# Retiming of the attention normalisation pieces and of the expert quad pipeline in the static plan

A Trainium2 kernel in raw Bass, reviewed for correctness before it was run.

## The reference

~~~python
import numpy as np
import jax
import jax.numpy as jnp
def _softmax(x, axis=-1):
    return jax.nn.softmax(x, axis=axis)
def _gelu(x):
    return jax.nn.gelu(x, approximate=True)
def _silu(x):
    return jax.nn.silu(x)
def _sigmoid(x):
    return jax.nn.sigmoid(x)
def _layernorm(x, axis=-1, eps=1e-05):
    m = jnp.mean(x, axis=axis, keepdims=True)
    v = jnp.var(x, axis=axis, keepdims=True)
    return (x - m) / jnp.sqrt(v + eps)
def _scatter_add(tgt, idx, src, axis=0):
    return tgt.at[idx].add(src)
def _segment_sum(src, seg, n):
    return jax.ops.segment_sum(src, seg, n)
kernel_name = 'mk_audio_tower_d1_tok_audfeat512_r4_99af03'
def setup_inputs(seed: int=0):
    np.random.seed(seed)
    _w = jnp.asarray
    def _rec_inputs():
        import jax
        import jax.numpy as jnp
        _rk = jax.random.key(seed)
        x = -0.000392918 + 0.999932 * jax.random.normal(jax.random.fold_in(_rk, 1), (8, 256, 128), jnp.float32)
        return x
    x = _rec_inputs()
    def _L0_tok_setup():
        import jax, jax.numpy as jnp
        import numpy as np
        B, T, D, H = (8, 1024, 128, 128)
        def _linear_params(key, d_in, d_out):
            k1, k2 = jax.random.split(key)
            bound = 1.0 / np.sqrt(d_in)
            W = jax.random.uniform(k1, (d_in, d_out), jnp.float32, -bound, bound)
            b = jax.random.uniform(k2, (d_out,), jnp.float32, -bound, bound)
            return (W, b)
        def _log_g(z):
            return jnp.where(z >= 0, jnp.log(jax.nn.relu(z) + 0.5), -jax.nn.softplus(-z))
        key = jax.random.key(seed)
        kx, kf, ki, kh = jax.random.split(key, 4)
        x = jax.random.normal(kx, (B, T, D), dtype=jnp.float32)
        Wf, bf = _linear_params(kf, D, H)
        Wi, bi = _linear_params(ki, D, H)
        Wh, bh = _linear_params(kh, D, H)
        return {'x': x, 'Wf': Wf, 'bf': bf, 'Wi': Wi, 'bi': bi, 'Wh': Wh, 'bh': bh}
    _L0_tok_all = _L0_tok_setup()
    _L0_tok_in = {k: v for k, v in _L0_tok_all.items() if k in ('Wf', 'bf', 'Wi', 'bi', 'Wh', 'bh')}
    del _L0_tok_all
    def _L0_attn_setup():
        import jax, jax.numpy as jnp
        import numpy as np
        NUM_HEADS = 8
        key = jax.random.key(seed)
        k1, k2, k3 = jax.random.split(key, 3)
        B, N, C = (4, 512, 128)
        x = jax.random.normal(k1, (B, N, C), dtype=jnp.float32)
        q_w = jax.random.normal(k2, (C, C), dtype=jnp.float32) * 0.02
        kv_w = jax.random.normal(k3, (2 * C, C), dtype=jnp.float32) * 0.02
        return {'x': x, 'q_w': q_w, 'kv_w': kv_w}
    _L0_attn_all = _L0_attn_setup()
    _L0_attn_in = {k: v for k, v in _L0_attn_all.items() if k in ('q_w', 'kv_w')}
    del _L0_attn_all
    def _L0_ffn_setup():
        import jax, jax.numpy as jnp
        import numpy as np
        B, S, D = (4, 512, 128)
        I = 96
        E = 16
        K = 2
        def _inv_softplus(v):
            return float(np.log(np.expm1(v)))
        def swiglu5(h, alpha, gate_scale, up_shift, gate_clamp_raw, up_clamp_raw):
            gate_clamp = jax.nn.softplus(gate_clamp_raw)
            up_clamp = jax.nn.softplus(up_clamp_raw)
            g = jnp.clip(h[..., ::2], -gate_clamp, gate_clamp)
            u = jnp.clip(h[..., 1::2], -up_clamp, up_clamp)
            return g * jax.nn.sigmoid(g * alpha) * gate_scale * (u + up_shift)
        key = jax.random.key(seed)
        ks = jax.random.split(key, 10)
        std = 0.02
        raw = _inv_softplus(7.0)
        act = jnp.array([1.702, 1.0, 1.0, raw, raw], dtype=jnp.float32)
        return {'x': jax.random.normal(ks[0], (B, S, D), dtype=jnp.float32), 'gate_w': jax.random.normal(ks[1], (D, E), dtype=jnp.float32) * 0.01, 'gate_b': jnp.zeros((E,), dtype=jnp.float32), 'shared_w1': jax.random.normal(ks[2], (D, 2 * I), dtype=jnp.float32) * std, 'shared_b1': jnp.zeros((2 * I,), dtype=jnp.float32), 'shared_w2': jax.random.normal(ks[3], (I, D), dtype=jnp.float32) * std, 'shared_b2': jnp.zeros((D,), dtype=jnp.float32), 'shared_act': act, 'expert_w1': jax.random.normal(ks[4], (E, D, 2 * I), dtype=jnp.float32) * std, 'expert_b1': jnp.zeros((E, 2 * I), dtype=jnp.float32), 'expert_w2': jax.random.normal(ks[5], (E, I, D), dtype=jnp.float32) * std, 'expert_b2': jnp.zeros((E, D), dtype=jnp.float32), 'expert_act': jnp.tile(act[None, :], (E, 1))}
    _L0_ffn_all = _L0_ffn_setup()
    _L0_ffn_in = {k: v for k, v in _L0_ffn_all.items() if k in ('gate_w', 'gate_b', 'shared_w1', 'shared_b1', 'shared_w2', 'shared_b2', 'shared_act', 'expert_w1', 'expert_b1', 'expert_w2', 'expert_b2', 'expert_act')}
    del _L0_ffn_all
    return {'x': x, 'L0_tok_Wf': _L0_tok_in['Wf'], 'L0_tok_bf': _L0_tok_in['bf'], 'L0_tok_Wi': _L0_tok_in['Wi'], 'L0_tok_bi': _L0_tok_in['bi'], 'L0_tok_Wh': _L0_tok_in['Wh'], 'L0_tok_bh': _L0_tok_in['bh'], 'L0_attn_q_w': _L0_attn_in['q_w'], 'L0_attn_kv_w': _L0_attn_in['kv_w'], 'L0_ffn_gate_w': _L0_ffn_in['gate_w'], 'L0_ffn_gate_b': _L0_ffn_in['gate_b'], 'L0_ffn_shared_w1': _L0_ffn_in['shared_w1'], 'L0_ffn_shared_b1': _L0_ffn_in['shared_b1'], 'L0_ffn_shared_w2': _L0_ffn_in['shared_w2'], 'L0_ffn_shared_b2': _L0_ffn_in['shared_b2'], 'L0_ffn_shared_act': _L0_ffn_in['shared_act'], 'L0_ffn_expert_w1': _L0_ffn_in['expert_w1'], 'L0_ffn_expert_b1': _L0_ffn_in['expert_b1'], 'L0_ffn_expert_w2': _L0_ffn_in['expert_w2'], 'L0_ffn_expert_b2': _L0_ffn_in['expert_b2'], 'L0_ffn_expert_act': _L0_ffn_in['expert_act']}
def reference(x, L0_tok_Wf, L0_tok_bf, L0_tok_Wi, L0_tok_bi, L0_tok_Wh, L0_tok_bh, L0_attn_q_w, L0_attn_kv_w, L0_ffn_gate_w, L0_ffn_gate_b, L0_ffn_shared_w1, L0_ffn_shared_b1, L0_ffn_shared_w2, L0_ffn_shared_b2, L0_ffn_shared_act, L0_ffn_expert_w1, L0_ffn_expert_b1, L0_ffn_expert_w2, L0_ffn_expert_b2, L0_ffn_expert_act):
    import jax
    import jax.numpy as jnp
    def _L0_tok_ref(x, Wf, bf, Wi, bi, Wh, bh):
        import jax, jax.numpy as jnp
        import numpy as np
        B, T, D, H = (8, 1024, 128, 128)
        def _linear_params(key, d_in, d_out):
            k1, k2 = jax.random.split(key)
            bound = 1.0 / np.sqrt(d_in)
            W = jax.random.uniform(k1, (d_in, d_out), jnp.float32, -bound, bound)
            b = jax.random.uniform(k2, (d_out,), jnp.float32, -bound, bound)
            return (W, b)
        def _log_g(z):
            return jnp.where(z >= 0, jnp.log(jax.nn.relu(z) + 0.5), -jax.nn.softplus(-z))
        b, t, h = (x.shape[0], x.shape[1], Wf.shape[1])
        zf = x @ Wf + bf
        zi = x @ Wi + bi
        zh = x @ Wh + bh
        diff = jax.nn.softplus(-zf) - jax.nn.softplus(-zi)
        log_f = -jax.nn.softplus(diff)
        log_i = -jax.nn.softplus(-diff)
        log_h0 = jnp.full((b, 1, h), jnp.log(jnp.float32(0.5)), dtype=x.dtype)
        log_tilde_h = _log_g(zh)
        log_val = jnp.concatenate([log_h0, log_i + log_tilde_h], axis=1)
        a_star = jnp.concatenate([jnp.zeros((b, 1, h), dtype=x.dtype), log_f], axis=1)
        log_h = a_star + jax.lax.cumlogsumexp(log_val - a_star, axis=1)
        return jnp.exp(log_h)
    def _L0_attn_ref(x, q_w, kv_w):
        import jax, jax.numpy as jnp
        import numpy as np
        NUM_HEADS = 8
        B, N, C = x.shape
        H = NUM_HEADS
        D = C // H
        halfB = B // 2
        q = (x @ q_w.T).reshape(B, N, H, D)
        kv = (x @ kv_w.T).reshape(B, N, 2, H, D)
        k, v = (kv[:, :, 0], kv[:, :, 1])
        k = jnp.concatenate([k[halfB:], k[:halfB]], axis=0)
        v = jnp.concatenate([v[halfB:], v[:halfB]], axis=0)
        scores = jnp.einsum('bnhd,bmhd->bhnm', q, k) / jnp.sqrt(jnp.float32(C))
        prob = jax.nn.softmax(scores, axis=-1)
        out = jnp.einsum('bhnm,bmhd->bndh', prob, v).reshape(B, N, C)
        return out
    def _L0_ffn_ref(x, gate_w, gate_b, shared_w1, shared_b1, shared_w2, shared_b2, shared_act, expert_w1, expert_b1, expert_w2, expert_b2, expert_act):
        import jax, jax.numpy as jnp
        import numpy as np
        B, S, D = (4, 512, 128)
        I = 96
        E = 16
        K = 2
        def _inv_softplus(v):
            return float(np.log(np.expm1(v)))
        def swiglu5(h, alpha, gate_scale, up_shift, gate_clamp_raw, up_clamp_raw):
            gate_clamp = jax.nn.softplus(gate_clamp_raw)
            up_clamp = jax.nn.softplus(up_clamp_raw)
            g = jnp.clip(h[..., ::2], -gate_clamp, gate_clamp)
            u = jnp.clip(h[..., 1::2], -up_clamp, up_clamp)
            return g * jax.nn.sigmoid(g * alpha) * gate_scale * (u + up_shift)
        shape = x.shape
        xf = x.reshape(-1, shape[-1])
        h = xf @ shared_w1 + shared_b1
        t = swiglu5(h, shared_act[0], shared_act[1], shared_act[2], shared_act[3], shared_act[4])
        z = t @ shared_w2 + shared_b2
        gate_logits = xf @ gate_w + gate_b
        gate_probs = jax.nn.softmax(gate_logits, -1)
        w, idx = jax.lax.top_k(gate_probs, K)
        w = w / jnp.sum(w, axis=-1, keepdims=True)
        cw = jnp.sum(jax.nn.one_hot(idx, E, dtype=xf.dtype) * w[..., None], axis=1)
        he = jnp.einsum('nd,edh->enh', xf, expert_w1) + expert_b1[:, None, :]
        a = expert_act
        te = swiglu5(he, a[:, 0, None, None], a[:, 1, None, None], a[:, 2, None, None], a[:, 3, None, None], a[:, 4, None, None])
        oe = jnp.einsum('enh,ehd->end', te, expert_w2) + expert_b2[:, None, :]
        y = jnp.einsum('ne,end->nd', cw, oe)
        return (y + z).reshape(shape)
    h = _L0_tok_ref(x, L0_tok_Wf, L0_tok_bf, L0_tok_Wi, L0_tok_bi, L0_tok_Wh, L0_tok_bh)
    h = h + _L0_attn_ref(_layernorm(h, axis=-1), L0_attn_q_w, L0_attn_kv_w)
    h = h + _L0_ffn_ref(_layernorm(h, axis=-1), L0_ffn_gate_w, L0_ffn_gate_b, L0_ffn_shared_w1, L0_ffn_shared_b1, L0_ffn_shared_w2, L0_ffn_shared_b2, L0_ffn_shared_act, L0_ffn_expert_w1, L0_ffn_expert_b1, L0_ffn_expert_w2, L0_ffn_expert_b2, L0_ffn_expert_act)
    return h
_drawn_inputs = setup_inputs
def setup_inputs(seed=0):
    import zlib
    import numpy as np
    out = dict(_drawn_inputs(seed))
    spreads = {'L0_ffn_gate_b': (0.0, 0.8),
     'L0_ffn_shared_b1': (0.0, 0.8),
     'L0_ffn_shared_b2': (0.0, 0.8),
     'L0_ffn_expert_b1': (0.0, 0.8),
     'L0_ffn_expert_b2': (0.0, 0.8)}
    factors = {'L0_tok_bf': 3.504,
     'L0_tok_bi': 4.863,
     'L0_attn_q_w': 8.0,
     'L0_attn_kv_w': 8.0,
     'L0_ffn_gate_w': 8.0,
     'L0_ffn_shared_w1': 8.0,
     'L0_ffn_shared_w2': 8.0,
     'L0_ffn_shared_act': 8.0,
     'L0_ffn_expert_w1': 8.0,
     'L0_ffn_expert_w2': 8.0,
     'L0_ffn_expert_act': 8.0}
    for name, (base, spread) in spreads.items():
        noise = np.random.default_rng([zlib.crc32(name.encode()), seed]).standard_normal(out[name].shape)
        drawn = base * np.exp(spread * noise) if base else spread * noise
        out[name] = jnp.asarray(drawn.astype(out[name].dtype))
    for name, factor in factors.items():
        out[name] = (out[name] * factor).astype(out[name].dtype)
    return out
~~~

## The kernel before

This version deadlocked:

~~~text
DeadlockException: Deadlock detected!
simulate(): machine quiescent with 23 timeline(s) still parked — deadlock:
  core 0 I-1299: parked on SemWait { wait: SyncWait { sync_type: semaphore, id: 126, ant_name: Some("slots_stored0"), wait_mode: sem_ge_imm, wait_value: Some(64), wait_reg: None }, receive_overhead_ns: 8 }
  core 0 I-1863: parked on SemWait { wait: SyncWait { sync_type: semaphore, id: 100, ant_name: Some("psum_full0"), wait_mode: sem_ge_imm, wait_value: Some(46), wait_reg: None }, receive_overhead_ns: 8 }
  core 0 I-1865: parked on DeviceAcquire { device: Engine { engine: Activation, component: WAIT_STAGE }, role: OTHER, parts: DeviceParts { mask: 65535, mode: 0 } }
  core 0 I-1867: parked on DeviceAcquire { device: Engine { engine: Activation, component: WAIT_STAGE }, role: OTHER, parts: DeviceParts { mask: 65535, mode: 0 } }
  core 0 I-1869: parked on DeviceAcquire { device: Engine { engine: Activation, component: WAIT_STAGE }, role: OTHER, parts: DeviceParts { mask: 65535, mode: 0 } }
  core 0 I-1871: parked on DeviceAcquire { device: Engine { engine: Activation, component: WAIT_STAGE }, role: OTHER, parts: DeviceParts { mask: 65535, mode: 0 } }
  core 0 I-1873: parked on DeviceAcquire { device: Engine { engine: Activation, component: WAIT_STAGE }, role: OTHER, parts: DeviceParts { mask: 65535, mode: 0 } }
  core 0 I-1874: parked on DeviceAcquire { device: Engine { engine: Activation, component: WAIT_STAGE }, role: OTHER, parts: DeviceParts { mask: 65535, mode: 0 } }
[cut]
~~~

Parts that the change does not touch are left out, as marked.

~~~python
from contextlib import ExitStack
import numpy as np
import concourse.bass as bass
from concourse import mybir
F32 = mybir.dt.float32
F32R = mybir.dt.float32r
BF16 = mybir.dt.bfloat16
I32 = mybir.dt.int32
U32 = mybir.dt.uint32
ALU = mybir.AluOpType
ACT = mybir.ActivationFunctionType
AX_X = mybir.AxisListType.X
P = 128
B, T, D = 8, 256, 128
N = T + 1
W = N + 1
UNITS = B // 2
H, DH = 8, 16
PAIRS = H // 2
E, I = 16, 96
TOPK = 2
CH = 5
SCORE_SCALE = float(D) ** -0.5
EPS = 1e-5
SET_EXP_LN = 6
SET_EXP_TANH = 0
GROUPS = ((0, 1), (2, 3))
SLOTS = P
QUAD = 4
def blocks_of(group):
    chosen = TOPK * 2 * N * len(group)
    blocks = (chosen - E) // SLOTS + E
    return -(-blocks // QUAD) * QUAD
NB = [blocks_of(g) for g in GROUPS]
NBMAX = max(NB)
QUADS = [n // QUAD for n in NB]
QUAD0 = [sum(QUADS[:g]) for g in range(len(GROUPS))]
GROUP_OF = {u: g for g, units in enumerate(GROUPS) for u in units}
NWR, NXS, NXT, NF, NYS, NGT = 3, 3, 2, 2, 2, 4
WCOLS = 2 * I + P
PAR = ("GHI", "GLO", "UHI", "ULO", "HA", "WSC")
NPAR = len(PAR)
GHI, GLO, UHI, ULO, HA, WSC = range(NPAR)
CONSTS = {}
_at = 0
for _name, _n in (("wtok", 3 * P), ("btok", 3), ("cmat", P), ("omat", P), ("wq", P), ("wk", P), ("wv", P),
                  ("ident", P), ("ones32", 64), ("mask8", P), ("maskp", 2), ("hot", H), ("gate_w", E),
                  ("gate_b", E), ("iota5", CH * E), ("order", P), ("thr", 17), ("iotab", NBMAX), ("eidx", 1),
                  ("tri", P), ("ones", P), ("below", 3 * E), ("below128", E), ("wsh", WCOLS), ("bias", WCOLS),
                  ("shared", 1), ("upshift", 1), ("ptab", 5), ("psh", 5)):
    CONSTS[_name] = (_at, _at + _n)
    _at += _n
NCONST = _at
NFIRST = CONSTS["wq"][0]
KR = 96
NSLOT = 4
LOW = 64
STAGES = {
    "T": [("token", t, k) for k, t in enumerate((0.0, 2.0, 4.0, 8.0, 11.0, 14.0, 17.0, 20.0, 23.0, 26.0))],
    "A": [("center", 0.0, 1), ("variance", 2.0, 1), ("scale", 5.0, 1), ("project", 7.0)]
    + [("max", 18.0 + 0.75 * (8 * s + 4 * c + t) + 1.5 * s, s, c, t) for s in range(2) for c in range(2) for t in range(PAIRS)]
    + [(n, 24.6 + d + 9.0 * s, s) for s in range(2) for n, d in (("mlast", 0.0), ("mtop", 0.6), ("plast", 1.2))],
    "B": [("value", 0.0)]
    + [("st", 1.0 + 0.75 * (8 * s + 4 * c + t) + 3.0 * s, s, c, t) for s in range(2) for c in range(2) for t in range(PAIRS)]
    + [(n, 7.5 + d + 9.0 * s, s) for s in range(2) for n, d in (("pv", 0.0), ("norm", 2.0))]
    + [("center", 20.0, 2), ("variance", 21.5, 2), ("scale", 23.5, 2), ("gate", 25.0), ("route", 26.0, 0),
       ("xrow", 26.5), ("route", 27.0, 1), ("shared", 28.0), ("route", 28.5, 2), ("sact", 30.0), ("zrow", 34.0)],
}
STARTS = {"T": (0.0, 32.0, 70.0, 112.0), "A": (31.0, 68.0, 110.0, 150.0), "B": (72.0, 112.0, 152.0, 190.0)}
GROUP_START = (141.0, 217.0)
QUAD_START = (166.0, 242.0)
def group_pieces(g):
    chunks = CH * len(GROUPS[g])
    out = [("count", 0.0, g), ("blocks", 0.3, g), ("begin", 0.6, g), ("taken", 0.9, g), ("place", 1.0, g), ("select", 1.2, g)]
    out += [("scatter", 2.0 + 1.0 * i, g, i // 2, i % 2) for i in range(2 * chunks)]
    begin = QUAD_START[g] - GROUP_START[g]
    pace = 4.2
    for q in range(QUADS[g]):
        out += [("weights", begin - 8.0 + pace * q, g, q), ("load", begin - 4.0 + pace * q, g, q),
                ("turn", begin + pace * q, g, q), ("up", begin + 1.0 + pace * q, g, q),
                ("down", begin + 5.2 + pace * q, g, q)]
    end = begin + 5.0 + pace * QUADS[g]
    out += [("gather", end + 1.6 * i, g, i) for i in range(chunks)]
    out += [("combine", end + 3.0 + 1.6 * i, g, i) for i in range(chunks)]
    return out
def plan():
    at = []
    for stage, pieces in STAGES.items():
        for u in range(UNITS):
            at += [(STARTS[stage][u] + when, name, u, *rest) for name, when, *rest in pieces]
    for g in range(len(GROUPS)):
        at += [(GROUP_START[g] + when, name, *rest) for name, when, *rest in group_pieces(g)]
    return [piece for _, *piece in sorted(at, key=lambda x: x[0])]
SLOTS_OF = {"max": ("max",), "mlast": ("mlast",), "plast": ("plast",), "st": ("st",), "pv": ("pv",),
            "center": ("cent",), "variance": ("var",), "scale": ("xc",), "project": ("q", "k"),
            "value": ("v0", "v1"), "gate": ("gate",), "xrow": ("xrow",), "shared": ("sg", "su"), "zrow": ("zrow",),
            "count": ("count", "place"), "begin": ("begin",), "select": ("select",), "turn": ("turn",), "up": ("up",),
            "down": ("down",)}
def slot_uses(pieces):
    uses = []
    for piece, *numbers in pieces:
        names = SLOTS_OF.get(piece, ())
        if piece == "token" and numbers[1] == 0:
            names, numbers = ("zf", "zi", "zh"), numbers[:1]
        uses += [(n, *numbers) for n in names]
    return uses
PLAN = plan()
USES = {name: n for n, name in enumerate(slot_uses(PLAN))}
def build(nc, x_in, consts_in, wcat_in, spill, xs_out, ys_out, out):
    ctx = ExitStack()
    with ctx:
        def sb(name, shape, dt=F32):
            return ctx.enter_context(nc.sbuf_tensor(name, shape, dt))
        def sem(name):
            return ctx.enter_context(nc.semaphore(name))
        cst = sb("cst", [P, NCONST])
        one = sb("one", [P, 1])
        eps = sb("eps", [P, 1])
        credit = sb("credit", [P, 1])
        arena = sb("arena", [P, 18 * 512])
        _used = [0]
        def part(*shape):
            n = int(np.prod(shape))
            a, _used[0] = _used[0], _used[0] + n
            names = "abcd"[:len(shape)]
            sizes = dict(zip(names, shape))
            return arena[:, a:a + n].rearrange(f"p ({' '.join(names)}) -> p {' '.join(names)}", **sizes)
        xt = part(2, T)
        zs = part(3, 2, T)
        earg = zs
        fexp = part(2, T)
        zmin = part(3, 2, T)
        zpos = part(2, T)
        zabs = part(2, 2, T)
        dlog = part(2, T)
        wlog = part(2, T)
        drel = part(2, T)
        half = part(2, T)
        gate = part(2, T)
        state = part(2, T)
        rmax = sb("rmax", [P, 2, N])
        _used[0] = 0
        xturn = part(NXT, QUAD, P)
        gq = part(NF, QUAD, P)
        uq = part(NF, QUAD, P)
        tq = part(NF, QUAD, P)
        ysb = part(NYS, QUAD, P)
        gat = part(NGT, TOPK, P)
        xs = part(NXS, QUAD, P)
        h1 = sb("h1", [P, 3, 2, W])
        xn1 = sb("xn1", [P, 2, W])
        stat1 = sb("stat1", [P, 2, W])
        qhl = sb("qhl", [P, 2, 2, W], F32R)
        khl = sb("khl", [P, 2, 2, W], F32R)
        qh, ql, kh, kl = qhl[:, 0], qhl[:, 1], khl[:, 0], khl[:, 1]
        qs = [sb(f"qs{i}", [KR + H, 2, PAIRS, W], F32R) for i in range(2)]
        ks = [sb(f"ks{i}", [KR + H, 2, PAIRS, 2, W], F32R) for i in range(2)]
        vpad = sb("vpad", [P, 2, 2, H, 32])
        vlast = sb("vlast", [P, 2, P])
        bq = sb("bq", [KR, 2, 4 * P + 8], F32R)
        bk = sb("bk", [KR + H, 2, 4 * P + 8], F32R)
        mx = sb("mx", [P, 2, 2, H])
        mxl = sb("mxl", [P, 2])
        pt = sb("pt", [P, 2, H, W])
        pl = sb("pl", [P, 2, W])
        rden = sb("rden", [P, W])
        h2n = sb("h2n", [P, 2, W])
        xn2 = sb("xn2", [P, 2, W])
        stat2 = sb("stat2", [P, 2, W])
        chunks_all = CH * UNITS
        gl = sb("gl", [P, CH, E])
        top = sb("top", [P, CH, 8])
        tix = sb("tix", [P, CH, 8], U32)
        rest = sb("rest", [P, CH, E])
        tix2 = sb("tix2", [P, CH, 8], U32)
        tixf = sb("tixf", [P, TOPK, CH])
        oh = sb("oh", [P, TOPK, chunks_all, E], BF16)
        both = sb("both", [P, chunks_all, 3, E], BF16)
        gm = sb("gm", [P, 3, CH])
        wts = sb("wts", [P, TOPK, chunks_all])
        prod = sb("prod", [P, TOPK, CH * 3, E])
        slotf = sb("slotf", [P, TOPK, CH * 3])
        sidx = sb("sidx", [P, TOPK, chunks_all], I32)
        cb = sb("cb", [P, 2 * P + 4 * E], BF16)
        tri, ones_b = cb[:, 0:P], cb[:, P:2 * P]
        below, below128 = cb[:, 2 * P:2 * P + 3 * E], cb[:, 2 * P + 3 * E:]
        junk = sb("junk", [P, 17])
        blk = sb("blk", [P, 1], BF16)
        endb = sb("endb", [P, 1])
        inb = sb("inb", [P, NBMAX])
        oht = sb("oht", [P, len(GROUPS), NBMAX], F32R)
        ohs = sb("ohs", [P, 2], F32R)
        elist = sb("elist", [P, len(GROUPS), NBMAX], I32)
        bpar = sb("bpar", [P, len(GROUPS), NPAR, NBMAX])
        tab = sb("tab", [P, 2, 5])
        clt = sb("clt", [P, 3, 2, 2])
        ptab = sb("ptab", [P, 2, NPAR])
        bhl = sb("bhl", [P, WCOLS], F32R)
        xrow = sb("xrow", [P, chunks_all, P])
        zrow = sb("zrow", [P, chunks_all, P])
        sgb = sb("sgb", [P, 2, W])
        sub = sb("sub", [P, 2, W])
        stb = sb("stb", [P, 2, W])
        wr = sb("wr", [P, NWR, QUAD, WCOLS])
        slot_mem = [ctx.enter_context(nc.psum_tensor(f"slot{i}", [P, 2, 512], F32)) for i in range(NSLOT)]
        def const(name):
            a, b = CONSTS[name]
            return cst[:, a:b]
        ident = const("ident")
        full = [sem(f"psum_full{i}") for i in range(NSLOT)]
        free = [sem(f"psum_free{i}") for i in range(NSLOT)]
        s_first, s_const = sem("first_loaded"), sem("const_loaded")
        s_x, s_out = sem("x_loaded"), sem("out_stored")
        s_init, s_clear, s_hot = sem("constants_set"), sem("tiles_cleared"), sem("hot_rows_written")
        s_zero, s_blank, s_ks = sem("tiles_zeroed"), sem("slots_blanked"), sem("keys_cleared")
        s_seta, s_setd = sem("act_setup"), sem("dve_setup")
        s_wr = [sem(f"weights{i}") for i in range(NWR)]
        s_xs = [sem(f"slots_loaded{i}") for i in range(NXS)]
        s_ys = [sem(f"slots_stored{i}") for i in range(NYS)]
        s_gt = [sem(f"gathered{i}") for i in range(NGT)]
        s_sc = [sem(f"scattered{i}") for i in range(len(GROUPS))]
        names = ("zmin zpos zabs ef ti tm dlog wlog rmax half drel rfac gfac dec trm rar fin ed eq er "
                 "efin rg rr den term state rec es h1 rs1 rs2 qh kh vpad spill_q spill_k stack bq bk nm "
                 "nml rden h2n gl top tix rest tixf oh both gd gexp gw xrow sth sgg ste zrow end oht "
                 "prod slotf sidx bpar gclip th gg te mix comb").split()
        S = {n: sem("r_" + n) for n in names}
        block = ctx.enter_context(nc.Block())
        def ge(eng, name, value):
            if value > 0:
                eng.wait_ge(S[name] if isinstance(name, str) else name, value)
        def slot(*name):
            return slot_mem[USES[name] % NSLOT]
        def take(eng, *name):
            ge(eng, free[USES[name] % NSLOT], USES[name] // NSLOT)
        def filled(eng, *name):
            eng.wait_ge(full[USES[name] % NSLOT], USES[name] // NSLOT + 1)
        def released(eng, *name):
            eng.wait_ge(free[USES[name] % NSLOT], USES[name] // NSLOT + 1)
        def fill(instr, *name):
            instr.then_inc(full[USES[name] % NSLOT], 1)
        def release(instr, *name):
            instr.then_inc(free[USES[name] % NSLOT], 1)
        def run(pieces):
            for piece, *numbers in PLAN:
                if piece in pieces:
                    pieces[piece](*numbers)
        x_units = x_in.rearrange("p (u s t) -> u p s t", u=UNITS, s=2)
        out_units = out.rearrange("(s u) n c -> u s n c", s=2)
        NSTACK = 9
        SETUP = 9
        INIT = 4
        ZEROED = 6
        def chunk(u, k):
            return CH * u + k
        def rows(k):
            return 2 if k == CH - 1 else P
        def tokens(tile, k):
            if k == CH - 1:
                return tile[:, :, N - 1]
            s, c = divmod(k, 2)
            return tile[:, s, c * P:(c + 1) * P]
        def first_unit(g):
            return GROUPS[g][0]
        def group_chunks(g):
            return CH * len(GROUPS[g])
        def quad(n):
            g = max(g for g in range(len(GROUPS)) if QUAD0[g] <= n)
            return g, n - QUAD0[g]
        @block.sync
        def _(sp):
            sp.dma_start(xt, x_units[0]).then_inc(s_x, 16)
# ... lines 272 to 417 left out
        def _(act):
# ... lines 419 to 492 left out
            def plast(u, s):
                filled(act, "plast", u, s)
                if u:
                    filled(act, "pv", u - 1, s)
                release(a(pl[:, s, :], slot("plast", u, s)[:, 0, 0:W], ACT.Exp, scale=SCORE_SCALE), "plast", u, s)
            def st_(u, s, c, t):
                if (c, t) == (0, 0):
                    if s:
                        filled(act, "pv", u, 0)
                    elif u:
                        ge(act, "h2n", 2 * u)
# ... lines 504 to 573 left out
        def _(dve):
# ... lines 575 to 650 left out
            def mtop(u, s):
# ... lines 652 to 656 left out
                v.tensor_scalar(qs[u % 2][KR:KR + H, s, :, 256], mxl[KR:KR + H, s:s + 1].to_broadcast([H, PAIRS]), -1.0, None,
                                ALU.mult).then_inc(S["nml"], 1)
            def norm(u, s):
                filled(dve, "pv", u, s)
                if u:
                    filled(dve, "zrow", u - 1)
                ge(dve, "h2n", 2 * u + s)
                v.reciprocal(rden[:, :], slot("pv", u, s)[:, 1, 0:W]).then_inc(S["rden"], 1)
                ge(dve, "rden", 2 * u + s + 1)
                release(v.tensor_tensor(rden[:, :], slot("pv", u, s)[:, 0, 0:W], rden[:, :], ALU.mult), "pv", u, s)
                released(dve, "pv", u, s)
                v.tensor_tensor(h2n[:, s, 0:N], rden[:, 0:N], h1[:, u % 3, s, 0:N], ALU.add).then_inc(S["h2n"], 1)
            def route(u, k):
# ... lines 670 to 838 left out
            dve.wait_ge(s_init, INIT)
            run({"token": token, "scale": scale, "project": project, "value": value, "max": max_, "mtop": mtop, "norm": norm,
                 "route": route, "shared": shared, "sact": sact, "blocks": blocks, "taken": taken, "place": place,
                 "select": select, "up": up, "combine": combine})
        @block.tensor
        def _(pe):
# ... lines 845 to 921 left out
            def st_(u, s, c, t):
# ... lines 923 to 926 left out
                fill(last, *name)
            def pv(u, s):
                name = ("pv", u, s)
                take(pe, *name)
                released(pe, "plast", u, s)
# ... lines 932 to 1041 left out
            run({"token": token, "center": center, "variance": variance, "scale": scale, "project": project, "value": value,
                 "max": max_, "mlast": mlast, "plast": plast, "st": st_, "pv": pv, "gate": gate_, "xrow": xrow_,
                 "shared": shared, "zrow": zrow_, "count": count, "begin": begin, "select": select, "turn": turn, "up": up,
                 "down": down})
def layout(inputs):
# ... lines 1047 to 1071 left out
    iota5 = np.repeat(np.tile(np.arange(E, dtype=np.float32), CH)[None], P, axis=0)
# ... lines 1073 to 1090 left out
    parts = {
# ... lines 1092 to 1099 left out
        "ones": np.ones((P, P), np.float32), "below": np.tile(lower, 3), "below128": lower * np.float32(SLOTS),
# ... lines 1101 to 1106 left out
def kernel(**inputs):
# ... lines 1108 to 1111 left out
    args = [nc.dram_tensor(k, a.shape, mybir.dt.from_np(a.dtype), kind="ExternalInput").ap() for k, a in arrays.items()]
    out = nc.dram_tensor("out", (B, N, D), F32, kind="ExternalOutput").ap()
    spill = nc.dram_tensor("spill", (UNITS, 4, P, 2, W), F32, kind="Internal").ap()
    xs = [nc.dram_tensor(f"xs{g}", (n * SLOTS, D), F32, kind="Internal").ap() for g, n in enumerate(NB)]
    ys = [nc.dram_tensor(f"ys{g}", (n * SLOTS, D), F32, kind="Internal").ap() for g, n in enumerate(NB)]
# ... lines 1117 to 1120 left out
~~~

## The change

Every engine walks one sorted `PLAN`, and all PSUM traffic shares a ring of four slots numbered in plan order. The change moves `norm` to one time unit after `pv` instead of two, so that the `pv` slot is handed back sooner. It also moves both groups' quad pipelines one unit later, so that `turn` and `up` fall elsewhere among the `max` pieces of the last unit. No arithmetic, buffer or semaphore is altered.

~~~diff
--- before.py
+++ after.py
@@ -61,15 +61,15 @@
     + [("max", 18.0 + 0.75 * (8 * s + 4 * c + t) + 1.5 * s, s, c, t) for s in range(2) for c in range(2) for t in range(PAIRS)]
     + [(n, 24.6 + d + 9.0 * s, s) for s in range(2) for n, d in (("mlast", 0.0), ("mtop", 0.6), ("plast", 1.2))],
     "B": [("value", 0.0)]
     + [("st", 1.0 + 0.75 * (8 * s + 4 * c + t) + 3.0 * s, s, c, t) for s in range(2) for c in range(2) for t in range(PAIRS)]
-    + [(n, 7.5 + d + 9.0 * s, s) for s in range(2) for n, d in (("pv", 0.0), ("norm", 2.0))]
+    + [(n, 7.5 + d + 9.0 * s, s) for s in range(2) for n, d in (("pv", 0.0), ("norm", 1.0))]
     + [("center", 20.0, 2), ("variance", 21.5, 2), ("scale", 23.5, 2), ("gate", 25.0), ("route", 26.0, 0),
        ("xrow", 26.5), ("route", 27.0, 1), ("shared", 28.0), ("route", 28.5, 2), ("sact", 30.0), ("zrow", 34.0)],
 }
 STARTS = {"T": (0.0, 32.0, 70.0, 112.0), "A": (31.0, 68.0, 110.0, 150.0), "B": (72.0, 112.0, 152.0, 190.0)}
 GROUP_START = (141.0, 217.0)
-QUAD_START = (166.0, 242.0)
+QUAD_START = (167.0, 243.0)
 def group_pieces(g):
     chunks = CH * len(GROUPS[g])
     out = [("count", 0.0, g), ("blocks", 0.3, g), ("begin", 0.6, g), ("taken", 0.9, g), ("place", 1.0, g), ("select", 1.2, g)]
     out += [("scatter", 2.0 + 1.0 * i, g, i // 2, i % 2) for i in range(2 * chunks)]
~~~

## The check

The check is the build for the chip, then a run in the instruction-level simulator with its race detector on. The run must end, and the outputs must be finite and agree with the reference within bounds. The ways it can end:

A. it passes
B. a data race: two accesses to the same memory (SBUF, PSUM or DRAM) that nothing orders, a PSUM bank conflict among them
C. a semaphore race: a wait that different increments can meet, or an increment or clear that is not ordered with a wait and can change what the wait sees
D. deadlock or hang: instructions wait on each other for ever, whether the build finds the cycle, the simulator stops, or the run times out
E. NaN or inf turns up in an output or on the way
F. wrong values: finite, but they differ from the reference by more than the check allows
G. a read of memory that was never written or still holds another tile's data, or an access out of bounds
H. the build refuses the kernel: no space, an operand or instruction that the hardware rules do not allow, or a check of the builder such as low-precision accumulation
I. the chip stops the program with an error

## The review, before the run

**Where the old plan stopped.** There were 169 slot uses (0 to 168) before time 166. From there: `turn` 0 = 169, `st` = 170, `up` 0 = 171, `st` = 172, `max` 0 = 173, `pv(2,1)` = 174, `max` 1 = 175, `max` 2 = 176, `turn` 1 = 177, `max` 3 = 178. `norm(2,1)` followed at 170.5.

Use 178 shares a slot with 174, which only `norm` releases. On the DVE, `max` 3 came before `norm` and waited for fill 178. That closes the cycle. The log's `psum_full0` >= 46 is use 180, the next fill that ACT would want, which agrees.

**The same stretch now.** `st` 169, `turn` 0 170, `st` 171, `max` 0 172, `up` 0 173, `pv(2,1)` 174, `max` 1 175, `max` 2 176, `norm`, `max` 3 177, `max` 4 178.
- `max` 0 and `up` 0 tie at 168.0. `max` 2 and `norm` tie at 169.5. The sort is stable and stage A is inserted first, so `max` leads in both.
- Only two fills lie between `pv` and `norm`. They need uses 171 and 172 back, from ACT `st` and DVE `max` 0, both earlier.
- Use 178 needs 174, and `norm` now precedes it on the DVE.

**The other `norm` pieces.**
- Times 80.5, 120.5, 160.5, 198.5 and 207.5 have no slot use between `pv` and `norm`.
- 89.5 has one `max` between. 129.5 has two, counting the tie.
- Waiting earlier is harmless: `pv` on PE depends only on plan-earlier work, such as exps, `plast` and releases.

**Other slots released in a later piece.**
- `mlast(3,0)` at 174.6 to `mtop` at 175.2: no use between. `mlast(3,1)` at 183.6 to 184.2: only `turn` 4.
- `shared` takes 203 and 204, and then come `up`/`down` (205, 206), `max` (207) and `sact`. This is safe if `sg` is released in `shared`, as the SBUF copies `sgb` and `sub` suggest. That code is not shown.
- `gate` is 196, with one `max` before `route` 0.
- Group 1: `count` and `place` are followed by `begin`, `sg`, `su`, `select`. `su` needs `count` back, released at the latest by `blocks` if that piece reads it. `select` needs `place` back, and that piece precedes it.

**Quad ring.** `up(q+1)` and `down(q)` fall at nominally the same time, and rounding may choose the order. Either order works: `gq`, `uq` and `tq` are two deep, and `te(q)` comes from `up(q)`.

`weights(q)` sits 0.6 before `down(q-3)`, whose read of `wr` must finish first (`NWR` = 3). If its queue waits there it waits forward in the plan. Everything PE needs to reach that `down` was issued on that queue earlier. The distance is unchanged by the edit. `load(q)` against `turn(q-3)` and `gather(i)` against `combine(i-4)` look backward.

**Races.** `norm` keeps its direct waits:
- `filled(dve, "pv", u, s)` covers the PSUM read.
- `filled(dve, "zrow", u - 1)` covers reuse of `h2n`; `zrow(2)` at 186 is before 198.5.
- `ge(dve, "h2n", 2 * u + s)` covers `rden`.
- `released(dve, "pv", u, s)` covers the product before the add.

None leans on a piece that used to run between.

**Semaphores.** Each slot use has one fill and one release, and the next fill of a slot waits for the previous release. Renumbering after use 168 therefore leaves every count unambiguous. `slots_stored0` >= 64 is four stores of eight quads, and `down` 7 at 201.6 precedes the first gather at 205.6.

**PSUM banks.** A slot is `[P, 2, 512]` fp32, two full 2 KiB banks. The Trainium skill's PSUM page puts accumulation and collision hazards inside a bank, so slots stay independent under any numbering.

**Numerics, shapes, dtypes, initialisation.** Untouched by the change.

**Least trusted place.** Group 1's `count` at 217.0 ties with `route(3,1)` and precedes `route(3,2)` at 218.5. If `both` were finished only in the third route piece, PE would wait for a DVE piece that stands behind `blocks`. The chain `oh both gd gexp gw` suggests that the third piece computes the weights. Group 0 starts after all its routes, so it is no evidence, and the old run never reached this point.

Chances: A 76%, B 4%, C 2%, D 10%, E 1%, F 4%, G 1%, H 1%, I 1%.

Forecast: A

## The result

The version passed the check. It also gave the right result on a Trainium2 chip.

## Why

The edit touches only the plan, so what had to hold is the order of pieces, above all around a ring of four PSUM slots. The risky shape is a slot filled in one piece and released by a later one. `pv` is of that kind: its slot comes back only at `release(v.tensor_tensor(rden[:, :], ...), "pv", u, s)` inside `norm`. With `NSLOT = 4`, the fourth slot use after `pv` needs that same slot.

**The earlier run decides the main point.** There are 169 uses (0 to 168) before time 166.
- In the old plan `pv(2,1)` is use 174, followed by `max` 1 (175), `max` 2 (176), `turn` 1 (177) and `max` 3 (178). Only then comes `norm(2,1)` at 170.5.
- On PE, `pv(2,1)` stands before `max` 3, and `max` 3 must take slot 2 with its `free` count at 178 // 4 = 44. The 44th release there is the one in `norm`.
- On DVE, `max` 3 stands before `norm`. PE's `max` 3 therefore waits for DVE's `norm`, which stands behind DVE's `max` 3, which waits for PE's fill. The bodies of `max_` are left out, so its waits are read off the `take` and `filled` helpers.
- The log fits: `psum_full0` >= 46 is use 180, which is `up` 1 or `down` 0 in that plan, the first fill past the block that ACT would want.

**The new plan keeps the count under four.** `pv(2,1)` is again 174, and `max` 1 and `max` 2 are 175 and 176. `norm` ties with `max` 2 at 169.5, and the stable sort puts stage A first. `max` 3 is 177 and `max` 4 is 178, both behind `norm` on DVE. The other seven `norm` pieces have at most two uses between `pv` and `norm`.

**Three uses between were already survivable.** In the old plan `pv(1,1)` at 128.5 and `norm(1,1)` at 130.5 had three `max` pieces between them, and that run went past them. The unit 2 case differed by one inserted `turn`, which made four.

**Either edit alone would clear this place by count; neither was run alone.** With `norm` at offset 1.0 and `QUAD_START` at 166, `norm` falls before `turn` 1. With `norm` at 2.0 and `QUAD_START` at 167, `turn` 1 moves to 171.2, after `norm`. Which one is needed elsewhere is not settled.

**Running `norm` earlier breaks no data order**, because it waits directly for the slot it reads and the tiles it reuses rather than leaning on neighbours. Its read of `h1` has no wait of its own in the piece; for that the pass is the evidence.
- `filled(dve, "pv", u, s)` orders the PSUM read.
- `ge(dve, "h2n", 2 * u + s)` covers the single `rden` tile.
- `filled(dve, "zrow", u - 1)` guards reuse of `h2n`; the tightest case, `zrow(2)` at 186, still precedes `norm(3,0)` at 198.5.

**Renumbering keeps the semaphore counts sound.** `take`, `filled`, `fill` and `release` all derive slot and count from `USES`, so every engine sees the same new number. A hand-written slot number could have gone wrong here.

**Later places rest on the pass.** `shared(2)` takes 203 and 204, and a `max` takes 207 before `sact`. Had `sg` been released on DVE only in `sact`, DVE would have stood at that `max` for ever. Group 1's `count` sits before `route(3,2)`. The old run reached neither place. The pass shows both hold, but the lines that make them hold are left out.

## On a chip

The Trainium skill's PSUM page says that data and `has_written` bits persist from kernel to kernel within a runtime process. Here the version also gave the right result on a Trainium2 chip, but nothing shown says after which kernel it ran or how often.

## The review in hindsight

The forecast was right. The deciding step was the recount around one release: "Use 178 needs 174, and `norm` now precedes it on the DVE." It rests on an exact count of slot uses and on a reading of the old log that fixed use 180 independently. The ties it resolved with the stable sort do not change the answer at this place.

The review then checked every other `norm` and several other slots released, or possibly released, in a later piece, instead of stopping at the repaired one. Its doubt about group 1's `count` against `route(3,2)` hung on lines that are left out; the pass closed it.

One thing it could have added from the code: the old plan already had three uses between `pv(1,1)` and its `norm` and ran past them. That agrees with a margin set by the ring size and makes the diagnosis firmer. It also did not say that either half of the edit would clear that place by count.

## What to carry to other kernels

When engines walk one static order and share a ring of N slots, look for every slot filled in one piece and released in a later one, and count the uses between. The Nth use after the fill needs that slot back, so the releasing piece must come before any piece in which the releasing engine waits for that use, or for anything that the filling engine does after it. Recount after any retiming, ties included, because one piece from an unrelated pipeline can turn a safe three into a deadlocking four, as the earlier run showed.
